# A change to a kernel

A Trainium2 kernel in raw Bass. Each change is traced through the code before it is run; then its result is given, and at the end why.

## The inputs

The reference program's inputs, by name, type and shape:

~~~text
x: float32 [32, 112, 256]
ctx_1024: float32 [32, 375, 256]
g_xattn: float32 [1]
g_ffn: float32 [1]
L0_xattn_Wq: float32 [64, 256]
L0_xattn_bq: float32 [64]
L0_xattn_Wk: float32 [64, 256]
L0_xattn_bk: float32 [64]
L0_xattn_Wv: float32 [256, 256]
L0_xattn_bv: float32 [256]
L0_ffn_Wr: float32 [256, 8]
L0_ffn_norm_w: float32 [8, 256]
L0_ffn_Wg: float32 [8, 256, 512]
L0_ffn_Wu: float32 [8, 256, 512]
L0_ffn_Wd: float32 [8, 512, 256]
L0_ffn_f_norm: float32 [256]
L0_ffn_fWg: float32 [256, 128]
L0_ffn_fWu: float32 [256, 128]
L0_ffn_fWd: float32 [128, 256]
~~~

## The kernel

This version passes the check below. Parts that the changes do not touch are left out, as marked.

~~~python
import numpy as np
import concourse.bass as bass
from concourse import mybir
from contextlib import ExitStack
F32 = mybir.dt.float32
F32R = mybir.dt.float32r
I32 = mybir.dt.int32
U32 = mybir.dt.uint32
ALU = mybir.AluOpType
ACT = mybir.ActivationFunctionType
AX = mybir.AxisListType
B, S, H, C = 32, 112, 256, 375
KC = C // 3
QK = 64
E, F, FB = 8, 512, 128
# ... lines 16 to 18 left out
G = 4
UNIT = 256
COLS = E * CAP // 128
FCOLS = 32
TABLE = COLS + FCOLS
# ... lines 24 to 30 left out
        self.engine, self.sem, self.n = engine, sem, 0
    def put(self, ins):
        ins.then_inc(self.sem, 1)
        self.n += 1
    def link(self, ins):
        self.put(ins)
        self.engine.wait_ge(self.sem, self.n)
    def wait(self):
        self.engine.wait_ge(self.sem, self.n)
# ... lines 40 to 44 left out
def settle(engine, sem):
    engine.sem_inc(sem, 1)
class Counts:
    def __init__(self, engine, j):
        self.engine, self.j, self.kept = engine, j, {}
    def __call__(self, a, c):
        if isinstance(self.j, int):
            return a * self.j + c
        if (a, c) not in self.kept:
            self.kept[a, c] = self.engine.snap(self.j * a + c)
        return self.kept[a, c]
    def wait(self, sem, a, c):
        v = self(a, c)
        if not isinstance(v, int) or v > 0:
            self.engine.wait_ge(sem, v)
def build(nc, x, ctx_rows, g2, wqT, bq, wkT, bk, wvT, bv, wr, norms, wg, wu, wd, fwg, fwu, fwd, out):
    stack = ExitStack()
    with stack:
        def sb(name, shape, dt=F32):
            return stack.enter_context(nc.sbuf_tensor(name, shape, dt))
# ... lines 65 to 68 left out
        before = sb("before", [S, S])
        ones = sb("ones", [128, 128])
# ... lines 71 to 73 left out
        iota_f = sb("iota_f", [128, 128])
        rev8 = sb("rev8", [S, E])
        ids = sb("ids", [S, G])
        ids_i = sb("ids_i", [S, G], I32)
        dummy_i = sb("dummy_i", [128, 2], I32)
        dummy_f = sb("dummy_f", [128, 2])
        zeros = sb("zeros", [128, 2 * H])
        exph = sb("exph", [S, 1])
        gates = sb("gates", [128, 2])
        tg = sb("tg", [128, 2])
        wq_sb = sb("wq_sb", [128, 2, QK])
        wk_sb = sb("wk_sb", [128, 2, QK])
        wv_sb = sb("wv_sb", [128, 2, H])
# ... lines 87 to 93 stand in the diff
        mv1 = sb("mv1", [S, 2, 2])
        arg1 = sb("arg1", [S, 2, 1])
        rs1 = sb("rs1", [S, 2, 1])
        y_sb = sb("y_sb", [S, 2, H])
        yT = sb("yT", [128, 2, S])
        ctxT = sb("ctxT", [128, 2, C])
        kpT = sb("kpT", [QK, C])
# ... lines 101 to 107 stand in the diff
        arg3 = sb("arg3", [S, 2, 3])
        rs3 = sb("rs3", [S, 2, 3])
        ab = sb("ab", [S, 2, 3])
        h_sb = sb("h_sb", [S, 2, H])
        zs = sb("zs", [KC, S])
        inv_t = sb("inv_t", [S, 2, 1])
        base = sb("base", [S, 2, H])
# ... lines 115 to 125 left out
        carry2 = sb("carry2", [S, E2], F32R)
# ... lines 127 to 141 left out
        lc_i = sb("lc_i", [S, 2, G * 3], I32)
        lc = sb("lc", [S, 2, G * 3])
        hot_lo = sb("hot_lo", [S, G * 3, 128], F32R)
        hot_col = sb("hot_col", [S, G * 3, TABLE], F32R)
        table = sb("table", [128, TABLE])
        gidx_f = sb("gidx_f", [128, TABLE])
        gidx = sb("gidx", [128, TABLE], I32)
        empty = sb("empty", [128, TABLE])
        sidx = sb("sidx", [128, TABLE], I32)
# ... lines 151 to 176 left out
        hw = sb("hw", [128, 4, H])
# ... lines 178 to 181 left out
        yo = sb("yo", [128, 2, H])
        bank = [stack.enter_context(nc.psum_tensor(f"bank{i}", [128, 512], F32)) for i in range(8)]
        ps_c0, ps_c1 = bank[0], bank[1]
        ps_q, ps_k, ps_s, ps_v, ps_o, ps_r = bank[2:8]
        r_logit = ps_r[0:S, 0:E]
# ... lines 187 to 198 stand in the diff
        ctx_in = [sem(f"ctx_in{i}") for i in range(4)]
        h_out = [sem(f"h_out{i}") for i in range(2)]
        base_out = [sem(f"base_out{i}") for i in range(2)]
        hg_in = [sem(f"hg_in{i}") for i in range(2)]
        added = [sem(f"added{i}") for i in range(2)]
# ... lines 204 to 209 left out
        LAST = B // G - 1
        N_CONST = 8
        def groups(engine, body, between=None, before_tail=None, first=0, loop=(2, 7), last=LAST + 3):
            for j in range(first, loop[0]):
                body(j)
            if between:
                between()
            with engine.Fori(loop[0], loop[1]) as j:
                body(j)
            if before_tail:
                before_tail()
            for j in range(loop[1], last):
                body(j)
        def there(j, k, off):
            return not isinstance(j, int) or 0 <= G * j + k + off < B
        def group_there(j, off):
            return not isinstance(j, int) or 0 <= j + off <= LAST
        block = stack.enter_context(nc.Block())
        @block.sync
        def _(sp):
            with nc.allow_non_contiguous_dma(reason="small constants"):
# ... lines 231 to 237 stand in the diff
            def load_ctx(ctx_row, slot):
                sp.dma_start(ctx_sb[0:S, slot],
                             ctx_rows[bass.ds(ctx_row, 3 * S), :].rearrange("(p c) d -> p c d", c=3)).then_inc(ctx_in[slot], 16)
                sp.dma_start(ctx_sb[S:KC, slot],
                             ctx_rows[bass.ds(ctx_row + 3 * S, C - 3 * S), :].rearrange("(p c) d -> p c d", c=3)).then_inc(ctx_in[slot], 16)
            load_x(0, 0)
            load_ctx(0, 0)
            sp.dma_start(wq_sb[:], wqT.rearrange("(k p) d -> p k d", p=128)).then_inc(s["const_in"], 16)
            sp.dma_start(wk_sb[:], wkT.rearrange("(k p) d -> p k d", p=128)).then_inc(s["const_in"], 16)
            sp.dma_start(wr_sb[:], wr.rearrange("(k p) d -> p k d", p=128)).then_inc(s["const_in"], 16)
            load_x(S, 1)
            load_ctx(C, 1)
            load_x(2 * S, 2)
            load_ctx(2 * C, 2)
            sp.wait_ge(s["c_gp"], 1)
            sp.dma_start(out[N:N + DUMMY, :].rearrange("(p c) d -> p (c d)", c=2), zeros[:]).then_inc(s["fill_out"], 16)
            def load_gate_up(src_g, src_u, src_n, width):
                sp.dma_start(raw_g[:, :, 0:width], src_g).then_inc(s["raw_gu"], 16)
                sp.dma_start(raw_u[:, :, 0:width], src_u).then_inc(s["raw_gu"], 16)
                with nc.allow_non_contiguous_dma(reason="8 B of a norm's weights per row"):
                    sp.dma_start(raw_n[:], src_n).then_inc(s["raw_gu"], 16)
# ... lines 259 to 262 left out
            def expert_down(e):
                sp.dma_start(raw_d[:], wd[bass.ds(e, 1)].rearrange("o (k p) d -> p (o k) d", p=128)).then_inc(s["raw_dn"], 16)
            def steps(j):
                n = Counts(sp, j)
                for k in range(4):
                    if there(j, k, 3):
                        n.wait(s["av_ps"], 4, k)
                        load_ctx(G * C * j + (k + 3) * C, (k + 3) % 4)
                        n.wait(s["x1_ok"], 4, k)
                        load_x(G * S * j + (k + 3) * S, (k + 3) % 4)
                    if there(j, k, -1):
# ... lines 274 to 276 left out
                        sp.dma_start(payload[bass.ds(row, S), 0:H], h_sb[:, p, :]).then_inc(h_out[p], 16)
                        n.wait(s["base_ok"], 4, k)
                        sp.dma_start(out[bass.ds(row, S), :], base[:, p, :]).then_inc(base_out[p], 16)
                    if k == 0 and group_there(j, -2):
                        n.wait(s["wd_ok"], 1, -1)
                        with nc.allow_non_contiguous_dma(reason="64 B of weights per token"):
                            sp.dma_start(payload[bass.ds(G * S * (j - 2), G * S), H:PAY].rearrange("(g p) c -> p g c", g=G),
                                         extra[:]).then_inc(s["ext_out"], 16)
            def weights(e):
                if not isinstance(e, int) or e > 0:
                    sp.wait_ge(s["gu_split"], e)
                expert_gate_up(e)
                if not isinstance(e, int) or e > 0:
                    sp.wait_ge(s["wd_split"], e)
                expert_down(e)
            steps(0)
            weights(0)
            groups(sp, steps, before_tail=lambda: weights(1), first=1)
            with sp.Fori(2, E) as e:
                weights(e)
            sp.wait_ge(s["gu_split"], E)
            load_gate_up(fwg.rearrange("(k p) f -> p k f", p=128), fwu.rearrange("(k p) f -> p k f", p=128), norms[:, E, :], FB)
            sp.wait_ge(s["wd_split"], E)
            sp.dma_start(raw_d[:, 0, :], fwd).then_inc(s["raw_dn"], 16)
            for p in range(2):
                sp.wait_ge(base_out[p], 16 * B // 2)
        @block.gpsimd
        def _(pool):
            own = Chain(pool, s["pool_own"])
# ... lines 306 to 312 stand in the diff
            own.put(gp.memset(extra[:], 0.0))
            own.put(gp.memset(table[:], 0.0))
            own.put(gp.memset(cnt2[:].bitcast(F32), 0.0))
            own.put(gp.memset(carry[:].bitcast(F32), 0.0))
            own.put(gp.memset(carry2[:].bitcast(F32), 0.0))
            own.link(gp.memset(zeros[:], 0.0))
            own.put(gp.affine_select(out=ident[:], in_=ones[:], compare_op=ALU.is_equal, fill=0.0, base=0,
                                     pattern=[[-1, 128]], channel_multiplier=1))
            own.link(gp.affine_select(out=before[:], in_=ones[0:S, 0:S], compare_op=ALU.is_gt, fill=0.0, base=0,
                                      pattern=[[1, S]], channel_multiplier=-1))
            pool.sem_inc(s["c_gp"], 1)
# ... lines 324 to 329 stand in the diff
                    if there(j, k, 2):
                        p = k % 2
                        n.wait(s["st1"], 4, k + 3)
                        settle(pool, s["settled"])
                        own.link(gp.tensor_scalar(arg1[:, p, :], mv1[:, p, 1:2], 1.0, LN_EPS, ALU.mult, ALU.add))
                        gp.tensor_tensor(rs1[:, p, :], arg1[:, p, :], exph[:], ALU.pow).then_inc(s["rs1_ok"], 1)
                    if there(j, k, 0):
                        n.wait(s["z_ok"], 4, k + 1)
# ... lines 338 to 343 stand in the diff
                        settle(pool, s["settled"])
                        own.link(gp.tensor_scalar(arg3[:, p, 0:1], mv2[:, p, 1:2], 1.0 + RMS_EPS, RMS_EPS * LN_EPS, ALU.mult, ALU.add))
                        gp.tensor_tensor(rs3[:, p, 0:1], arg3[:, p, 0:1], exph[:], ALU.pow).then_inc(s["rs3_ok"], 1)
                        own.link(gp.tensor_scalar(arg3[:, p, 1:2], mv2[:, p, 1:2], 1.0, LN_EPS, ALU.mult, ALU.add))
                        own.link(gp.tensor_tensor(rs3[:, p, 1:2], arg3[:, p, 1:2], exph[:], ALU.pow))
                        n.wait(s["rs3_ok"], 4, k)
                        own.put(gp.tensor_tensor(rs3[:, p, 2:3], arg3[:, p, 0:1], rs3[:, p, 0:1], ALU.mult))
                        own.put(gp.tensor_tensor(ab[:, p, 2:3], mv2[:, p, 0:1], rs3[:, p, 1:2], ALU.mult))
                        own.link(gp.tensor_scalar(ab[:, p, 0:1], rs3[:, p, 1:2], tg[0:S, 1:2], 1.0, ALU.mult, ALU.add))
                        own.link(gp.tensor_scalar(ab[:, p, 1:2], ab[:, p, 2:3], tg[0:S, 1:2], -1.0, ALU.mult, ALU.mult))
                        n.wait(s["inv_rd"], 4, k - 2)
                        gp.tensor_tensor(inv_t[:, p, :], rs3[:, p, 1:2], rs3[:, p, 2:3], ALU.mult).then_inc(s["inv_ok"], 1)
# ... lines 356 to 361 stand in the diff
                own.link(gp.tensor_scalar(arg1[:, t, :], mv1[:, t, 1:2], 1.0, LN_EPS, ALU.mult, ALU.add))
                gp.tensor_tensor(rs1[:, t, :], arg1[:, t, :], exph[:], ALU.pow).then_inc(s["rs1_ok"], 1)
            own.restart()
            groups(pool, steps)
            pool.wait_ge(s["plan_ok"], 1)
            pool.wait_ge(s["ext_out"], 16 * (B // G))
            pool.wait_ge(s["fill_out"], 16)
# ... lines 369 to 374 stand in the diff
                for i in range(2):
                    gp.indirect_dma_start(out=hg[:, i, :], out_offset=None, in_=payload,
                                          in_offset=bass.IndirectOffsetOnAxis(ap=gidx_now[:, i:i + 1], axis=0)).then_inc(hg_in[i], 16)
            def ahead(u, parity):
                col = pool.value_load(ucol[0:1, bass.ds(u + 1, 1)], min_val=0, max_val=TABLE - 2)
                pool.wait_ge(s["wi_ok"], pool.snap(u + 1))
                settle(pool, s["settled"])
                gp.tensor_tensor(hw[:, bass.ds(parity * 2, 2), :], hg[:, :, 0:H], wi_next[:].unsqueeze(2).to_broadcast([128, 2, H]),
                                 ALU.mult).then_inc(s["hw_ok"], 1)
                pool.wait_ge(s["hw_ok"], pool.snap(u + 1))
                pool.wait_ge(s["gT_ps"], pool.snap(u + 1))
                gather(u + 1, col)
            def scatter(u):
                pool.wait_ge(s["yo_ok"], pool.snap(u + 2))
                own.link(gp.tensor_copy(sidx_now[:], sidx_u[:, bass.ds(u, 1), :].rearrange("p o c -> p (o c)")))
                for i in range(2):
                    gp.indirect_dma_start(out=out, out_offset=bass.IndirectOffsetOnAxis(ap=sidx_now[:, i:i + 1], axis=0),
                                          in_=yo[:, i, :], in_offset=None, compute_op=ALU.add).then_inc(added[i], 16)
# ... lines 393 to 399 left out
            with pool.Fori(1, n_units) as g:
# ... lines 401 to 405 left out
                pool.sem_inc(s["yo_free"], 1)
# ... lines 407 to 410 left out
                pool.wait_ge(hg_in[i], pool.snap(n_units * 16 + 32))
        @block.scalar
        def _(act_e):
            sc = nc.scalar
            act_e.wait_ge(s["const_in"], 16 * N_CONST)
# ... lines 416 to 424 stand in the diff
                sc.activation(yT[:], ps_q[:, 0:2 * S].rearrange("p (k q) -> p k q", k=2), ACT.Copy).then_inc(s["yT_ok"], 1)
            def proj(n, k, off):
                c = k + off + 1
                n.wait(s["kp_ps"], 4, c)
                sc.activation(kpT[:], ps_k[0:QK, 0:C], ACT.Identity, bias=bk_sb[:]).then_inc(s["kp_ok"], 1)
                n.wait(s["qp_ps"], 4, c)
                sc.activation(qpT[:], ps_q[0:QK, 2 * S:3 * S], ACT.Identity, bias=bq_sb[:]).then_inc(s["qp_ok"], 1)
            def steps(j):
                n = Counts(act_e, j)
                for k in range(4):
                    if there(j, k, 0):
                        n.wait(s["s_ps"], 4, k + 1)
                        n.wait(s["zs_ok"], 4, k - 1)
                        sc.activation(z_sb[:, k % 2], ps_s[0:KC, 0:3 * S].rearrange("p (c q) -> p c q", c=3),
                                      ACT.Sigmoid, scale=1.0 / float(np.sqrt(QK))).then_inc(s["z_ok"], 1)
                    if there(j, k, -2):
                        n.wait(s["hT_ps"], 4, k - 1)
                        sc.activation(hT[:], ps_v[:, 2 * S:4 * S].rearrange("p (k q) -> p k q", k=2), ACT.Copy).then_inc(s["hT_ok"], 1)
                    if k == 2 and group_there(j, -1):
                        n.wait(s["top_ok"], 1, 0)
                        sc.activation(sg[:, 0, :], expo[:], ACT.Sigmoid)
                        sc.activation(sg[:, 1, :], expo[:], ACT.Sigmoid, scale=-1.0).then_inc(s["ex_ok"], 1)
                    if there(j, k, 0):
                        n.wait(s["av_ps"], 4, k + 1)
                        sc.activation(avT[:], ps_v[:, 0:2 * S].rearrange("p (k q) -> p k q", k=2), ACT.Copy).then_inc(s["av_ok"], 1)
# ... lines 450 to 457 left out
            def split_gate_up(q, count):
                act_e.wait_ge(s["raw_gu"], count(48))
                for k in range(2):
                    sc.activation(wg_sb[q][:, 0, k, :], raw_g[:, k, :], ACT.Copy, scale=raw_n[:, k:k + 1])
                    last = sc.activation(wu_sb[q][:, 0, k, :], raw_u[:, k, :], ACT.Copy, scale=raw_n[:, k:k + 1])
                last.then_inc(s["gu_hi"], 1)
            def split_down(q, count):
                act_e.wait_ge(s["raw_dn"], count(16))
                sc.activation(wd_sb[q][:, 0], raw_d[:], ACT.Copy).then_inc(s["wd_hi"], 1)
            def split_first():
# ... lines 468 to 470 left out
            act_e.wait_ge(s["plan_ok"], 1)
            def next_hT(u1):
                act_e.wait_ge(s["gT_ps"], u1)
                sc.activation(hgT[:, 0, :], bank[0][:], ACT.Copy).then_inc(s["gT_hi"], 1)
            def unit(g, ft):
                g1 = act_e.snap(g + 1)
                def upper(f):
                    act_e.wait_ge(prod_ok[f], g1)
                    sc.activation(act[:, 0, f, :], prod[:, f, :], ACT.Copy).then_inc(hi_ok[f], 1)
                for f in range(ft):
                    act_e.wait_ge(gate_ps[f], g1)
                    sc.activation(gel[:, f, :], bank[1 + f % 2][:, 0:UNIT], ACT.Gelu).then_inc(gel_ok[f], 1)
# ... lines 483 to 502 left out
        def _(dve):
            own = Chain(dve, s["dve_own"])
            v = nc.vector
            dve.sem_inc(s["yo_ok"], 1)
# ... lines 507 to 511 left out
            own.link(v.tensor_copy(iota_f[:], iota_i[:]))
            own.put(v.tensor_scalar(rev8[:], iota_f[0:S, 0:E], -1.0, float(E), ALU.mult, ALU.add))
            dve.wait_ge(s["c_tanh"], 3)
            own.put(v.tensor_copy(extra[:, :, E:E + 1], tg[0:S, 1:2].unsqueeze(1).to_broadcast([S, G, 1])))
            own.wait()
            dve.sem_inc(s["c_dve"], 1)
            def stats1(n, k, off):
                slot, p = (k + off) % 4, (k + off) % 2
                n.wait(x_in[slot], 16, 16 * ((k + off) // 4 + 1))
                own.link(v.bn_stats(stat1[:, p, :], x_sb[:, slot, :]))
                v.bn_aggr(mv1[:, p, :], stat1[:, p, :]).then_inc(s["st1"], 1)
            def normal1(n, k, off):
                slot, p = (k + off) % 4, (k + off) % 2
# ... lines 525 to 533 stand in the diff
                src = logit
                for i in range(2):
                    mx = m12[:, i, :].unsqueeze(2).to_broadcast([S, G, E])
                    own.link(v.tensor_tensor(eq[:], src[:], mx, ALU.is_equal))
                    own.link(v.tensor_tensor(eq[:], eq[:], rev, ALU.mult))
                    own.link(v.tensor_reduce(out=mi3[:, :, i], in_=eq[:], axis=AX.X, op=ALU.max))
                    own.link(v.tensor_tensor(oh[:, :, i, :], rev, mi3[:, :, i:i + 1].to_broadcast([S, G, E]), ALU.is_equal))
                    if i == 0:
                        own.link(v.scalar_tensor_tensor(rest[:], oh[:, :, 0, :], -1e30, logit[:], ALU.mult, ALU.add))
# ... lines 543 to 548 left out
                v.tensor_tensor(cnt[:], oh[:, :, 0, :], oh[:, :, 1, :], ALU.add).then_inc(s["top_ok"], 1)
# ... lines 550 to 552 left out
            def one_pos(n, src, psem, rsem, dst):
                n.wait(s[psem], 1, 0)
                v.tensor_tensor(pm[:], oh[:], src.unsqueeze(2).to_broadcast([S, G, 2, E]), ALU.mult).then_inc(s[rsem], 1)
                n.wait(s[rsem], 1, 0)
                own.link(v.tensor_reduce(out=dst, in_=pm[:], axis=AX.X, op=ALU.add))
            def overflow(n):
                own.link(v.tensor_scalar(drop[:], pos[:], float(CAP), None, ALU.is_ge))
                own.link(v.tensor_reduce(out=ovf[:], in_=drop[:], axis=AX.X, op=ALU.max))
                own.link(v.tensor_scalar(keep[:], ovf[:], -1.0, 1.0, ALU.mult, ALU.add))
                own.put(v.tensor_copy(cnt2[:, :, E:E + 1], ovf[:].unsqueeze(2)))
                v.tensor_tensor(cnt2[:, :, 0:E], cnt[:].bitcast(F32), keep[:].unsqueeze(2).to_broadcast([S, G, E]),
                                ALU.mult).then_inc(s["cnt2_ok"], 1)
                own.wait()
                n.wait(s["cnt2_ok"], 1, 0)
            def slots(n):
                own.put(v.tensor_scalar(pen[:, :, 0:2], ovf[:].unsqueeze(2).to_broadcast([S, G, 2]), 16384.0, float(E * CAP), ALU.mult, ALU.add))
                own.put(v.tensor_scalar(pen[:, :, 2:3], keep[:].unsqueeze(2), 16384.0, float(E * CAP), ALU.mult, ALU.add))
                own.link(v.scalar_tensor_tensor(cpos[:], mi3[:], -float(CAP), cpos[:], ALU.mult, ALU.add))
# ... lines 571 to 577 stand in the diff
                exv = ex[:].rearrange("p (g e) -> p g e", e=E)
                own.put(v.tensor_tensor(wnum[:], exv, cnt2[:, :, 0:E].bitcast(F32), ALU.mult))
                own.link(v.tensor_reduce(out=den[:, 0, :], in_=exv, axis=AX.X, op=ALU.add))
                own.link(v.reciprocal(den[:, 1, :], den[:, 0, :]))
# ... lines 582 to 615 stand in the diff
                    if k == 3 and group_there(j, -1):
                        n.wait(s["pos2_ps"], 1, 0)
                        own.put(v.tensor_copy(cpos[:, :, 2:3], r_pos2[:, :, E:E + 1]))
                        one_pos(n, r_pos2[:, :, 0:E], "pos2_ps", "pos2_rd", cpos[:, :, 0:2])
                    if there(j, k, 2):
                        normal1(n, k, 2)
                    if there(j, k, -1):
                        n.wait(s["rs3_ok"], 4, k)
                        n.wait(h_out[p], 32, 16 * ((k - 1) // 2))
                        v.tensor_scalar(h_sb[:, p, :], x1[:, p, :], mv2[:, p, 0:1], rs3[:, p, 0:1],
                                        ALU.subtract, ALU.mult).then_inc(s["h_ok"], 1)
                    if k == 2 and group_there(j, -1):
                        carry_on(carry, cnt, E, None, n)
# ... lines 629 to 658 stand in the diff
                for k in range(2):
                    own.put(v.scalar_tensor_tensor(wg_sb[q][:, 1, k, :], raw_g[:, k, :], raw_n[:, k:k + 1],
                                                   wg_sb[q][:, 0, k, :].bitcast(F32), ALU.mult, ALU.subtract))
                    last = v.scalar_tensor_tensor(wu_sb[q][:, 1, k, :], raw_u[:, k, :], raw_n[:, k:k + 1],
                                                  wu_sb[q][:, 0, k, :].bitcast(F32), ALU.mult, ALU.subtract)
                    if k == 0:
                        own.put(last)
                own.wait()
                last.then_inc(s["gu_split"], 1)
            def split_down(q, count):
                dve.wait_ge(s["wd_hi"], count)
                v.tensor_tensor(wd_sb[q][:, 1], raw_d[:], wd_sb[q][:, 0].bitcast(F32), ALU.subtract).then_inc(s["wd_split"], 1)
            def split_first():
# ... lines 672 to 684 stand in the diff
            own.link(v.tensor_scalar(nun[:], tot_i[:], 1.0, None, ALU.max))
            own.put(v.memset(cum[:], 0.0))
            own.wait()
            for e in range(E + 1):
                own.link(v.tensor_tensor(cum[:, e + 1:e + 2], cum[:, e:e + 1], nun[:, e:e + 1], ALU.add))
            own.put(v.tensor_copy(cum_i[:], cum[:]))
            own.put(v.tensor_scalar(step8[:], nun[:, 0:E], -2.0, float(CAP // 128), ALU.mult, ALU.add))
            own.link(v.tensor_tensor(begun[:], iota_f[:, 0:UNITS].unsqueeze(2).to_broadcast([128, UNITS, E + 1]),
                                     cum[:, 1:E + 2].unsqueeze(1).to_broadcast([128, UNITS, E + 1]), ALU.is_ge))
            own.link(v.tensor_tensor(ucol3[:], begun[:, :, 0:E], step8[:].unsqueeze(1).to_broadcast([128, UNITS, E]), ALU.mult))
            own.link(v.tensor_reduce(out=ucol_f[:], in_=ucol3[:], axis=AX.X, op=ALU.add))
            own.link(v.scalar_tensor_tensor(ucol[:], iota_f[:, 0:UNITS], 2.0, ucol_f[:], ALU.mult, ALU.add))
# ... lines 697 to 703 stand in the diff
                own.link(v.tensor_tensor(w9[:], hg[:, :, H:W_FB + 1], uhot[:, bass.ds(u, 1), :].to_broadcast([128, 2, E + 1]), ALU.mult))
                own.put(v.tensor_reduce(out=w_next[:], in_=w9[:], axis=AX.X, op=ALU.add))
                own.link(v.tensor_reduce(out=w_exp[:], in_=w9[:, :, 0:E], axis=AX.X, op=ALU.add))
                v.tensor_tensor(wi_next[:], w_exp[:], hg[:, :, W_INV], ALU.mult).then_inc(s["wi_ok"], 1)
            def next_hT(u1):
                dve.wait_ge(s["gT_hi"], u1)
                v.tensor_tensor(hgT[:, 1, :], bank[0][:], hgT[:, 0, :].bitcast(F32), ALU.subtract).then_inc(s["gT_ok"], 1)
            def unit(g, ft):
                g1 = dve.snap(g + 1)
                g2 = dve.snap(g + 2)
                def product(f):
                    dve.wait_ge(gel_ok[f], g1)
                    dve.wait_ge(up_ps[f], g1)
                    v.tensor_tensor(prod[:, f, :], gel[:, f, :], bank[3 + f % 2][:, 0:UNIT], ALU.mult).then_inc(prod_ok[f], 1)
# ... lines 718 to 728 left out
                dve.wait_ge(s["yo_free"], g1)
                dve.wait_ge(s["hw_ok"], g1)
# ... lines 731 to 738 left out
                ins.then_inc(s["yo_ok"], 1)
                dve.wait_ge(s["yo_ok"], g2)
# ... lines 741 to 761 left out
        def _(pe):
            t = nc.tensor
            def mm(o, l, r, first, last):
                return t.matmul(o, l, r, start=first, stop=last)
            def transposes(n, k, off):
                slot, p, c = (k + off) % 4, (k + off) % 2, k + off + 1
                n.wait(ctx_in[slot], 32, 32 * ((k + off) // 4 + 1))
                for h, bk_ in enumerate((ps_c0, ps_c1)):
                    n.wait(s[f"c{h}_ok"], 4, c - 1)
                    for i in range(3):
                        last = t.transpose(bk_[:, i * KC:(i + 1) * KC], ctx_sb[:, slot, i, h * 128:(h + 1) * 128], ident[0:KC, 0:KC])
                    last.then_inc(s[f"c{h}_ps"], 1)
                n.wait(s["y_ok"], 4, c)
                n.wait(s["qp_ok"], 4, c - 1)
                for h in range(2):
                    last = t.transpose(ps_q[:, h * S:(h + 1) * S], y_sb[:, p, h * 128:(h + 1) * 128], ident[0:S, 0:S])
                last.then_inc(s["yT_ps"], 1)
            def projections(n, k, off):
                c = k + off + 1
                n.wait(s["c0_ok"], 4, c)
                n.wait(s["c1_ok"], 4, c)
                n.wait(s["kp_ok"], 4, c - 1)
                for h in range(2):
                    last = mm(ps_k[0:QK, 0:C], wk_sb[:, h, :], ctxT[:, h, :], h == 0, h == 1)
                last.then_inc(s["kp_ps"], 1)
                n.wait(s["yT_ok"], 4, c)
                for h in range(2):
                    last = mm(ps_q[0:QK, 2 * S:3 * S], wq_sb[:, h, :], yT[:, h, :], h == 0, h == 1)
                last.then_inc(s["qp_ps"], 1)
            def ranks(n, dst, counts, total, n_e, ok, ps):
                n.wait(s[ok], 1, 0)
                mm(dst, before_r[:], counts[:], True, False)
# ... lines 794 to 799 stand in the diff
                    if there(j, k, 0):
                        n.wait(s["kp_ok"], 4, k + 1)
                        n.wait(s["qp_ok"], 4, k + 1)
                        n.wait(s["z_ok"], 4, k)
                        for i in range(3):
                            last = mm(ps_s[0:KC, i * S:(i + 1) * S], kpT[:, i * KC:(i + 1) * KC], qpT[:], True, True)
                        last.then_inc(s["s_ps"], 1)
                    if there(j, k, -2):
                        p = k % 2
                        n.wait(s["h_ok"], 4, k - 1)
                        n.wait(s["av_ok"], 4, k if there(j, k, -1) else k - 1)
                        for h in range(2):
                            last = t.transpose(ps_v[:, (2 + h) * S:(3 + h) * S], h_sb[:, p, h * 128:(h + 1) * 128], ident[0:S, 0:S])
                        last.then_inc(s["hT_ps"], 1)
                    if there(j, k, -1):
                        p = (k - 1) % 2
# ... lines 816 to 824 stand in the diff
                        n.wait(s["hT_ok"], 4, k - 1)
                        for h in range(2):
                            for i in range(3):
                                last = mm(ps_v[:, h * S:(h + 1) * S], ctx_sb[:, slot, i, h * 128:(h + 1) * 128],
                                          z_sb[:, k % 2, i, :], i == 0, i == 2)
# ... lines 830 to 850 stand in the diff
                        if k == 3 and group_there(j, -1):
                            n.wait(s["pos2_rd"], 1, 0)
# ... lines 853 to 858 stand in the diff
            pe.wait_ge(s["c_tanh"], 3)
            n = Counts(pe, 0)
            transposes(n, -2, 2)
# ... lines 862 to 869 stand in the diff
                    pe.wait_ge(hg_in[i], u16)
                    for h in range(2):
                        last = t.transpose(bank[0][:, h * UNIT + i * 128:h * UNIT + (i + 1) * 128],
                                           hg[:, i, h * 128:(h + 1) * 128], ident[:])
                last.then_inc(s["gT_ps"], 1)
            def unit(g, e1, ft, q):
                g1 = pe.snap(g + 1)
                parts = ((0, 0), (0, 1), (1, 0))
                pe.wait_ge(s["gT_ok"], g1)
                for f in range(ft):
                    for w, bk_, done, read in ((wg_sb[q], bank[1 + f % 2], gate_ps[f], gel_ok), (wu_sb[q], bank[3 + f % 2], up_ps[f], prod_ok)):
                        if f >= 2:
                            pe.wait_ge(read[f - 2], g1)
                        for h in range(2):
                            for a, b in parts:
                                last = mm(bk_[:, 0:UNIT], w[:, a, h, f * 128:(f + 1) * 128], hgT[:, b, h * UNIT:(h + 1) * UNIT],
                                          h == 0 and (a, b) == (0, 0), h == 1 and (a, b) == (1, 0))
                        last.then_inc(done, 1)
                pe.wait_ge(s["yo_ok"], g1)
                pe.wait_ge(s["wd_split"], e1)
                for f in range(ft):
                    pe.wait_ge(act_ok[f], g1)
                    for i in range(2):
                        for a, b in parts:
                            last = mm(bank[5 + i][:, 0:H], act[:, a, f, i * 128:(i + 1) * 128], wd_sb[q][:, b, f, :],
                                      f == 0 and (a, b) == (0, 0), f == ft - 1 and (a, b) == (1, 0))
                    if f == ft - 1:
                        last.then_inc(s["dn_ps"], 1)
# ... lines 898 to 900 left out
            with pe.Fori(0, E // 2) as i2:
                for q in range(2):
# ... lines 903 to 905 left out
                    pe.wait_ge(s["gu_split"], e1)
# ... lines 907 to 911 left out
            pe.wait_ge(s["gu_split"], E + 1)
# ... lines 913 to 940 left out
~~~

## The check

Each version is built for the chip and then run in the instruction-level simulator with its race detector on. The run must end, and the outputs must be finite and agree with the reference within bounds. A version can fail by a data race, a semaphore race, a deadlock, NaN or inf, wrong values, a read of memory that it has not written, or a refusal by the build. The simulator fills memory that was never written with NaN and refuses most reads of bytes that still belong to an earlier tile. The race detector takes semaphore waits and drains, with what follows from them, as order. Queue order serves between TensorE's matmuls and transposes, except in the row-tile case below; on another engine it does not order a compute instruction's write after an earlier compute instruction's read, whatever the distance. It also counts as data races, when nothing orders them, two engines on one PSUM bank and 32-partition quadrant, reads included; two matmuls from different row tiles of one tiling mode into one bank and quadrant; and two Pool instructions in which different Q7 cores both read or both write the same 16 partitions, the cores being counted from each operand's start partition. A wait on an engine's compute instruction covers its earlier compute instructions. Most reads of SBUF or PSUM bytes last written under another tensor's name are refused, padding included.

## Change 1, to the kernel above

~~~diff
--- before.py
+++ after.py
@@ -87,7 +87,7 @@
         wr_sb = sb("wr_sb", [128, 2, E])
         bq_sb = sb("bq_sb", [QK, 1])
         bk_sb = sb("bk_sb", [QK, 1])
-        bv_sb = sb("bv_sb", [S, H])
+        bv_sb = sb("bv_sb", [KC, H])
         x_sb = sb("x_sb", [S, 4, H])
         ctx_sb = sb("ctx_sb", [KC, 4, 3, H])
         stat1 = sb("stat1", [S, 2, 6])
@@ -101,7 +101,6 @@
         qpT = sb("qpT", [QK, S])
         z_sb = sb("z_sb", [KC, 2, 3, S])
         avT = sb("avT", [128, 2, S])
-        xb = sb("xb", [S, 2, H])
         x1 = sb("x1", [S, 2, H])
         stat2 = sb("stat2", [S, 2, 6])
         mv2 = sb("mv2", [S, 2, 2])
@@ -187,12 +186,12 @@
         r_pos = ps_r[0:S, 32:32 + G * E].rearrange("p (g e) -> p g e", e=E)
         r_pos2 = ps_r[0:S, 64:64 + G * E2].rearrange("p (g e) -> p g e", e=E2)
         r_tab = ps_r[:, 128:128 + TABLE]
-        r_tot = ps_r[:, 256:256 + E + 2]
+        r_tot = ps_s[:, 0:E + 2]
         names = ("const_in wts_in w_aff c_gp c_dve c_tanh dve_own act_own pool_own "
                  "st1 rs1_ok y_ok yT_ps c0_ps c1_ps yT_ok c0_ok c1_ok kp_ps qp_ps kp_ok qp_ok s_ps z_ok "
                  "av_ps av_ok o_ps x1_ok st2 rs3_ok h_ok base_ok zs_ok inv_ok inv_rd hT_ps hT_ok lg_ps lg_ok "
-                 "top_ok ex_ok pos_ps pos_rd cnt2_ok pos2_ps pos2_rd wd_ok hot_ok tab_ps tab_ok ext_out "
-                 "tot_ps plan_ok fill_out raw_gu raw_dn gu_hi gu_split wd_hi wd_split gT_ps gT_hi gT_ok wi_ok hw_ok yo_ok yo_free "
+                 "top_ok ex_ok pos_ps pos_rd cnt2_ok pos2_ps pos2_rd wd_ok lc_ok hlo_ok hot_ok carried tab_ps tab_ok ext_out "
+                 "tot_ps plan_ok rows_ok fill_out raw_gu raw_dn gu_hi gu_split wd_hi wd_split gT_ps gT_hi gT_ok wi_ok hw_ok yo_ok yo_free "
                  "dn_ps settled").split()
         s = {n: sem(n) for n in names}
         x_in = [sem(f"x_in{i}") for i in range(4)]
@@ -231,7 +230,7 @@
                 sp.dma_start(gates[:], g2.rearrange("(o a) -> o a", o=1).to_broadcast([128, 2])).then_inc(s["const_in"], 16)
                 sp.dma_start(bq_sb[:], bq.rearrange("(p o) -> p o", o=1)).then_inc(s["const_in"], 16)
                 sp.dma_start(bk_sb[:], bk.rearrange("(p o) -> p o", o=1)).then_inc(s["const_in"], 16)
-                sp.dma_start(bv_sb[:], bv.rearrange("(o a) -> o a", o=1).to_broadcast([S, H])).then_inc(s["const_in"], 16)
+                sp.dma_start(bv_sb[:], bv.rearrange("(o a) -> o a", o=1).to_broadcast([KC, H])).then_inc(s["const_in"], 16)
             sp.dma_start(wv_sb[:], wvT.rearrange("(k p) d -> p k d", p=128)).then_inc(s["const_in"], 16)
             def load_x(row, slot):
                 sp.dma_start(x_sb[:, slot, :], x[bass.ds(row, S), :]).then_inc(x_in[slot], 16)
@@ -306,7 +305,7 @@
             gp = nc.gpsimd
             own.put(gp.memset(ones[:], 1.0))
             own.put(gp.iota(iota_i[:], [[1, 128]], 0, 0))
-            own.put(gp.iota(ids_i[:], [[S, G]], 1, 1))
+            own.put(gp.iota(ids_i[:], [[S, G]], 1 - G * S, 1))
             own.put(gp.iota(dummy_i[:], [[128, 2]], N + 1, 1))
             own.put(gp.memset(exph[:], -0.5))
             own.put(gp.memset(mi3[:], 0.0))
@@ -324,6 +323,12 @@
             pool.sem_inc(s["yo_free"], 1)
             pool.sem_inc(s["dn_ps"], 1)
             pool.wait_ge(s["c_tanh"], 3)
+            def hot_rows(n, half):
+                n.wait(s["lc_ok"], 1, -1)
+                part = 3 * G // 2
+                gp.tensor_tensor(hot_lo[:, half * part:(half + 1) * part, :], iota_f[0:S, :].unsqueeze(1).to_broadcast([S, part, 128]),
+                                 lc[:, 0, half * part:(half + 1) * part].unsqueeze(2).to_broadcast([S, part, 128]),
+                                 ALU.is_equal).then_inc(s["hlo_ok"], 1)
             def steps(j):
                 n = Counts(pool, j)
                 for k in range(4):
@@ -338,6 +343,8 @@
                         n.wait(s["o_ps"], 4, k)
                         own.link(gp.tensor_tensor(zs[:], z_sb[:, k % 2, 0, :], z_sb[:, k % 2, 1, :], ALU.add))
                         gp.tensor_tensor(zs[:], zs[:], z_sb[:, k % 2, 2, :], ALU.add).then_inc(s["zs_ok"], 1)
+                    if k == 0 and group_there(j, -2) and not there(j, k, -1):
+                        hot_rows(n, 0)
                     if there(j, k, -1):
                         p = (k - 1) % 2
                         n.wait(s["st2"], 4, k)
@@ -356,6 +363,10 @@
                         n.wait(base_out[p], 32, 16 * ((k - 1) // 2))
                         settle(pool, s["settled"])
                         gp.tensor_scalar(base[:, p, :], x1[:, p, :], ab[:, p, 0:1], ab[:, p, 1:2], ALU.mult, ALU.add).then_inc(s["base_ok"], 1)
+                        if k == 0 and group_there(j, -2):
+                            hot_rows(n, 0)
+                    if k == 0 and group_there(j, -2):
+                        hot_rows(n, 1)
                 own.restart()
             for t in range(2):
                 pool.wait_ge(s["st1"], t + 1)
@@ -369,6 +380,7 @@
             for p in range(2):
                 pool.wait_ge(h_out[p], 16 * B // 2)
                 pool.wait_ge(base_out[p], 16 * B // 2)
+            pool.wait_ge(s["rows_ok"], 1)
             def gather(u, col):
                 own.put(gp.tensor_copy(sidx_u[:, bass.ds(u, 1), :].rearrange("p o c -> p (o c)"), sidx[:, bass.ds(col, 2)]))
                 own.link(gp.tensor_copy(gidx_now[:], gidx[:, bass.ds(col, 2)]))
@@ -416,9 +428,11 @@
             sc.activation(tg[:], gates[:], ACT.Tanh).then_inc(s["c_tanh"], 1)
             act_e.wait_ge(s["c_tanh"], 1)
             sc.activation(wv_sb[:], wv_sb[:], ACT.Copy, scale=tg[:, 0:1]).then_inc(s["c_tanh"], 1)
-            sc.activation(bv_sb[:], bv_sb[:], ACT.Copy, scale=tg[0:S, 0:1]).then_inc(s["c_tanh"], 1)
+            sc.activation(bv_sb[:], bv_sb[:], ACT.Copy, scale=tg[0:KC, 0:1]).then_inc(s["c_tanh"], 1)
             def head(n, k, off):
                 c = k + off + 1
+                n.wait(s["c0_ps"], 4, c)
+                sc.activation(ctxT[:, 0, :], ps_c0[:, 0:C], ACT.Copy).then_inc(s["c0_ok"], 1)
                 n.wait(s["c1_ps"], 4, c)
                 sc.activation(ctxT[:, 1, :], ps_c1[:, 0:C], ACT.Copy).then_inc(s["c1_ok"], 1)
                 n.wait(s["yT_ps"], 4, c)
@@ -525,9 +539,6 @@
                 n.wait(s["rs1_ok"], 4, k + off + 1)
                 v.tensor_scalar(y_sb[:, p, :], x_sb[:, slot, :], mv1[:, p, 0:1], rs1[:, p, :],
                                 ALU.subtract, ALU.mult).then_inc(s["y_ok"], 1)
-            def ctx_half(n, k, off):
-                n.wait(s["c0_ps"], 4, k + off + 1)
-                v.tensor_copy(ctxT[:, 0, :], ps_c0[:, 0:C]).then_inc(s["c0_ok"], 1)
             def top2():
                 rev = rev8[:].unsqueeze(1).to_broadcast([S, G, E])
                 own.link(v.tensor_reduce(out=m12[:, 0, :], in_=logit[:], axis=AX.X, op=ALU.max))
@@ -571,7 +582,8 @@
                 own.link(v.tensor_tensor(slot_i[:].rearrange("p (g c) -> p g c", c=3), cpos[:], pen[:], ALU.add))
                 own.put(v.tensor_single_scalar(lc_i[:, 0, :], slot_i[:], 127, ALU.bitwise_and))
                 own.link(v.tensor_single_scalar(lc_i[:, 1, :], slot_i[:], 7, ALU.logical_shift_right))
-                own.link(v.tensor_copy(lc[:], lc_i[:]))
+                v.tensor_copy(lc[:], lc_i[:]).then_inc(s["lc_ok"], 1)
+            def weights(n):
                 n.wait(s["ex_ok"], 1, 0)
                 own.link(v.reciprocal(ex[:], sg[:, 1, :]))
                 own.link(v.tensor_tensor(ex[:], ex[:], sg[:, 0, :], ALU.mult))
@@ -582,34 +594,39 @@
                 own.link(v.tensor_scalar(den[:, 0, :], den[:, 1, :], tg[0:S, 1:2], None, ALU.mult))
                 v.tensor_tensor(extra[:, :, 0:E], wnum[:], den[:, 0, :].unsqueeze(2).to_broadcast([S, G, E]),
                                 ALU.mult).then_inc(s["wd_ok"], 1)
-            def hots(n):
-                for i in range(G * 3):
-                    own.put(v.tensor_scalar(hot_lo[:, i, :], iota_f[0:S, :], lc[:, 0, i:i + 1], None, ALU.is_equal))
+            def hots(n, part):
+                for i in part:
                     ins = v.tensor_scalar(hot_col[:, i, :], iota_f[0:S, 0:TABLE], lc[:, 1, i:i + 1], ids[:, i // 3:i // 3 + 1],
                                           ALU.is_equal, ALU.mult)
                     if i < G * 3 - 1:
                         own.put(ins)
                     else:
                         ins.then_inc(s["hot_ok"], 1)
-                own.wait()
-                n.wait(s["hot_ok"], 1, -1)
+            def add_table(n):
+                n.wait(s["tab_ps"], 1, -1)
+                v.tensor_tensor(table[:], table[:], r_tab, ALU.add).then_inc(s["tab_ok"], 1)
+            def next_ids(n):
+                own.link(v.tensor_scalar(ids[:], ids[:], float(G * S), None, ALU.add))
             def steps(j):
                 n = Counts(dve, j)
+                tail = isinstance(j, int) and j > LAST
                 for k in range(4):
                     if there(j, k, 2):
                         stats1(n, k, 2)
                     if there(j, k, -1):
                         p, slot = (k - 1) % 2, (k - 1) % 4
                         n.wait(s["o_ps"], 4, k)
-                        own.link(v.scalar_tensor_tensor(xb[:, p, :], bv_sb[:], ps_o[0:S, H:H + 1], x_sb[:, slot, :], ALU.mult, ALU.add))
                         n.wait(s["base_ok"], 4, k - 2)
-                        v.tensor_tensor(x1[:, p, :], ps_o[0:S, 0:H], xb[:, p, :], ALU.add).then_inc(s["x1_ok"], 1)
+                        v.tensor_tensor(x1[:, p, :], ps_o[0:S, 0:H], x_sb[:, slot, :], ALU.add).then_inc(s["x1_ok"], 1)
                         n.wait(s["x1_ok"], 4, k)
                         own.link(v.bn_stats(stat2[:, p, :], x1[:, p, :]))
                         v.bn_aggr(mv2[:, p, :], stat2[:, p, :]).then_inc(s["st2"], 1)
-                    if k == 1 and group_there(j, -2):
-                        n.wait(s["tab_ps"], 1, -1)
-                        v.tensor_tensor(table[:], table[:], r_tab, ALU.add).then_inc(s["tab_ok"], 1)
+                        if k == 0 and tail:
+                            n.wait(s["lc_ok"], 1, -1)
+                            next_ids(n)
+                            hots(n, range(0, 4))
+                    if k == 1 and group_there(j, -2) and not tail:
+                        add_table(n)
                     if k == 2 and group_there(j, -1):
                         one_pos(n, r_pos, "pos_ps", "pos_rd", pos[:])
                         overflow(n)
@@ -629,30 +646,37 @@
                     if k == 3 and group_there(j, -1):
                         slots(n)
                         carry_on(carry2, cnt2, E2, None, n)
-                    if k == 0 and group_there(j, -2):
-                        hots(n)
-                        own.link(v.tensor_scalar(ids[:], ids[:], float(G * S), None, ALU.add))
+                        if tail:
+                            dve.sem_inc(s["carried"], 1)
+                            dve.wait_ge(s["lc_ok"], B // G)
+                            next_ids(n)
+                            hots(n, range(3 * G))
+                        weights(n)
+                    if k == 0 and group_there(j, -2) and not tail:
+                        n.wait(s["lc_ok"], 1, -1)
+                        next_ids(n)
+                        hots(n, range(3 * G))
                     if there(j, k, -2):
                         p = k % 2
                         n.wait(s["inv_ok"], 4, k - 1)
                         v.tensor_copy(inv_g[:, (k - 2) % 4:(k - 2) % 4 + 1], inv_t[:, p, :]).then_inc(s["inv_rd"], 1)
                         n.wait(s["lg_ps"], 4, k - 1)
                         v.tensor_copy(logit[:, (k - 2) % 4, :], r_logit).then_inc(s["lg_ok"], 1)
-                    if there(j, k, 2):
-                        ctx_half(n, k, 2)
+                        if k == 0 and tail:
+                            hots(n, range(4, 3 * G))
                     if k == 1 and group_there(j, -1):
                         n.wait(s["lg_ok"], 4, k - 1)
                         n.wait(s["inv_rd"], 4, k - 1)
                         n.wait(s["ext_out"], 16, -16)
                         top2()
+                        if tail:
+                            add_table(n)
                 own.restart()
             n = Counts(dve, 0)
             stats1(n, -2, 2)
             stats1(n, -1, 2)
             normal1(n, -2, 2)
             normal1(n, -1, 2)
-            ctx_half(n, -2, 2)
-            ctx_half(n, -1, 2)
             own.restart()
             def split_gate_up(q, count):
                 dve.wait_ge(s["gu_hi"], count)
@@ -672,13 +696,7 @@
                 split_gate_up(0, 1)
                 split_down(0, 1)
                 own.restart()
-            groups(dve, steps, between=split_first)
-            dve.wait_ge(s["tab_ok"], B // G)
-            own.put(v.tensor_scalar(gidx[:], table[:], 1.0, -1.0, ALU.max, ALU.add))
-            own.link(v.tensor_scalar(empty[:], table[:], 0.0, None, ALU.is_equal))
-            own.link(v.tensor_tensor(empty[:].rearrange("p (u c) -> p u c", c=2), empty[:].rearrange("p (u c) -> p u c", c=2),
-                                     dummy_f[:].unsqueeze(1).to_broadcast([128, TABLE // 2, 2]), ALU.mult))
-            own.put(v.scalar_tensor_tensor(sidx[:], table[:], -1.0, empty[:], ALU.add, ALU.add))
+            groups(dve, steps, between=split_first, last=LAST + 2)
             dve.wait_ge(s["tot_ps"], 1)
             own.link(v.tensor_scalar(tot_i[:], r_tot[:, 0:E + 1], float(UNIT - 1), None, ALU.add))
             own.link(v.tensor_single_scalar(tot_i[:], tot_i[:], 8, ALU.logical_shift_right))
@@ -697,7 +715,15 @@
             dve.sem_inc(s["plan_ok"], 1)
             own.put(v.tensor_scalar(uhot[:, :, 0:1], begun[:, :, 0:1], -1.0, 1.0, ALU.mult, ALU.add))
             own.link(v.tensor_tensor(uhot[:, :, 1:E + 1], begun[:, :, 0:E], begun[:, :, 1:E + 1], ALU.subtract))
+            add_table(Counts(dve, LAST + 2))
+            dve.wait_ge(s["tab_ok"], B // G)
+            own.put(v.tensor_scalar(gidx[:], table[:], 1.0, -1.0, ALU.max, ALU.add))
+            own.link(v.tensor_scalar(empty[:], table[:], 0.0, None, ALU.is_equal))
+            own.link(v.tensor_tensor(empty[:].rearrange("p (u c) -> p u c", c=2), empty[:].rearrange("p (u c) -> p u c", c=2),
+                                     dummy_f[:].unsqueeze(1).to_broadcast([128, TABLE // 2, 2]), ALU.mult))
+            own.put(v.scalar_tensor_tensor(sidx[:], table[:], -1.0, empty[:], ALU.add, ALU.add))
             own.restart()
+            dve.sem_inc(s["rows_ok"], 1)
             def weights_of(u, u16):
                 for i in range(2):
                     dve.wait_ge(hg_in[i], u16)
@@ -794,6 +820,12 @@
                 for i in range(G - 1):
                     mm(dst[:, i + 1:G, :], ones_r[:, 0:S], counts[:, i, :].unsqueeze(1).to_broadcast([S, G - 1 - i, n_e]), False, False)
                 mm(dst, ones_r[:, 0:S], total[:, 0:n_e].unsqueeze(1).to_broadcast([S, G, n_e]), False, True).then_inc(s[ps], 1)
+            def table_part(n):
+                n.wait(s["hot_ok"], 1, -1)
+                n.wait(s["hlo_ok"], 2, -2)
+                for i in range(3 * G):
+                    last = mm(r_tab, hot_lo[:, i, :], hot_col[:, i, :], i == 0, i == 3 * G - 1)
+                last.then_inc(s["tab_ps"], 1)
             def steps(j):
                 n = Counts(pe, j)
                 for k in range(4):
@@ -816,9 +848,9 @@
                         n.wait(s["av_ok"], 4, k)
                         n.wait(s["x1_ok"], 4, k - 1)
                         for h in range(2):
-                            mm(ps_o[0:S, 0:H], avT[:, h, :], wv_sb[:, h, :], h == 0, h == 1)
+                            mm(ps_o[0:S, 0:H], avT[:, h, :], wv_sb[:, h, :], h == 0, False)
                         n.wait(s["zs_ok"], 4, k)
-                        mm(ps_o[0:S, H:H + 1], zs[:], ones[0:KC, 0:1], True, True).then_inc(s["o_ps"], 1)
+                        mm(ps_o[0:S, 0:H], zs[:], bv_sb[:], False, True).then_inc(s["o_ps"], 1)
                     if there(j, k, 0):
                         slot = k % 4
                         n.wait(s["z_ok"], 4, k + 1)
@@ -830,21 +862,21 @@
                         last.then_inc(s["av_ps"], 1)
                     if k > 0 and group_there(j, -2 if k == 1 else -1):
                         n.wait(s["lg_ok"], 4, min(k - 2, B - 4 * j) if isinstance(j, int) else k - 2)
-                    if k == 1 and group_there(j, -2):
-                        n.wait(s["hot_ok"], 1, -1)
-                        for i in range(3 * G):
-                            last = mm(r_tab, hot_lo[:, i, :], hot_col[:, i, :], i == 0, i == 3 * G - 1)
-                        last.then_inc(s["tab_ps"], 1)
+                    if k == 1 and group_there(j, -2) and j != LAST + 1:
+                        table_part(n)
                     if k == 2 and group_there(j, -1):
                         ranks(n, r_pos, cnt, carry, E, "top_ok", "pos_ps")
                     if k == 3 and group_there(j, -1):
                         ranks(n, r_pos2, cnt2, carry2, E2, "cnt2_ok", "pos2_ps")
+                        if j == LAST + 1:
+                            pe.wait_ge(s["carried"], 1)
+                            mm(r_tot[:, 0:E + 1], ones[0:S, :], carry2[:, 0:E + 1].bitcast(F32), True, True).then_inc(s["tot_ps"], 1)
                     if there(j, k, 1):
                         projections(n, k, 1)
                     if there(j, k, -2):
                         n.wait(s["hT_ok"], 4, k - 1)
                         n.wait(s["lg_ok"], 4, k - 2)
-                        if k == 1 and group_there(j, -2):
+                        if k == 1 and group_there(j, -2) and j != LAST + 1:
                             n.wait(s["tab_ok"], 1, -1)
                         if k == 2 and group_there(j, -1):
                             n.wait(s["pos_rd"], 1, 0)
@@ -853,6 +885,10 @@
                         for h in range(2):
                             last = mm(r_logit, hT[:, h, :], wr_sb[:, h, :], h == 0, h == 1)
                         last.then_inc(s["lg_ps"], 1)
+                    if j == LAST + 1 and k == 1:
+                        pe.wait_ge(s["lg_ok"], B)
+                        table_part(n)
+                        pe.wait_ge(s["tab_ok"], LAST)
                     if there(j, k, 2):
                         transposes(n, k, 2)
             pe.wait_ge(s["c_dve"], 1)
@@ -862,8 +898,6 @@
             projections(n, -1, 1)
             transposes(n, -1, 2)
             groups(pe, steps)
-            pe.wait_ge(s["tab_ok"], B // G)
-            mm(r_tot[:, 0:E + 1], ones[0:S, :], carry2[:, 0:E + 1].bitcast(F32), True, True).then_inc(s["tot_ps"], 1)
             pe.wait_ge(s["plan_ok"], 1)
             def next_hT(u16):
                 for i in range(2):
~~~

### Trace

1. The hunks, in order.
- `bv_sb` goes from [S, H] to [KC, H]; its DMA broadcast and its tanh scaling follow.
- `xb` is removed; `x1` becomes `ps_o + x_sb`.
- `r_tot` moves from `ps_r` (bank 7) to `ps_s` (bank 4).
- New semaphores are `lc_ok hlo_ok carried rows_ok`.
- `ids_i` starts at `1 - G*S`, and `next_ids` now runs before `hots`.
- Pool gets `hot_rows`, in two halves, and waits for `rows_ok`.
- ACT `head` takes over the copy of `ps_c0` into `ctxT[:, 0]`; the DVE's `ctx_half` disappears from the prologue and from `steps`.
- `slots` is split, `weights` moves, `add_table` and the tail are rearranged, and the DVE's groups end at `last=LAST + 2`.
- PE accumulates `zs.T @ bv_sb` into `ps_o`, gains `table_part`, and moves the total.

2. Is the bias matmul equal to the old bias? `zs` is [125, 112] and `bv_sb` is [125, 256] with equal rows. The sum over 125 partitions gives rowsum(zs)·bv, the old product. The group opens at `h == 0`, stays open with `False, False`, and closes with the third matmul. Nothing else starts in bank 6 in between. `pe.wait_ge(s["c_tanh"], 3)` precedes, so the scaled `bv_sb` is visible. Closed.

3. Does `x1` lose an order with the link on `xb`? `x1[:, p]` was last read by `h_sb` on the DVE two tokens back and by Pool's `base`. `n.wait(s["base_ok"], 4, k - 2)` covers Pool. The DVE read is covered by the `own.link(v.bn_stats(stat2...))` of the token between. `x_sb` is released by `x1_ok`, which is now incremented by its last reader. Closed.

4. Is `ctxT[:, 0]` safe on ACT? `head` waits `c0_ps >= c`, copies, and increments `c0_ok`; PE's `projections` waits `c0_ok >= c`. The write after the previous projection's read has the same position as the write of `ctxT[:, 1]` two lines below; the order of `proj` and `head` calls is in left-out lines 450 to 457. Bank 0 is rewritten by PE only after `c0_ok >= c - 1`. The data path of `c0` itself shows no fault.

5. The removed block also took a wait from the DVE: `n.wait(s["c0_ps"], 4, k + off + 1)`. Did another access rely on it? The DVE's `normal1` writes `y_sb[:, p, :]`, and its only own wait is `n.wait(s["rs1_ok"], 4, k + off + 1)`. PE's `transposes` reads `y_sb[:, p, ...]` into `ps_q` and increments `yT_ps`; `normal1` has no wait for `yT_ps`. So writing token t+2 over token t's buffer needs an order from elsewhere.

6. Middle trip, t = 4j+k. Before `normal1(n, k, 2)` the DVE waits `o_ps >= t`. PE increments `o_ps` to t in its step t, after the transposes of token t, which were issued in step t-2. A wait on that matmul covers earlier PE instructions. For t = 1: `o_ps >= 1` comes from PE step 1, after the prologue's `transposes(n, -1, 2)`, which reads `y_sb[:, 1]`. Ordered for t ≥ 1.

7. First trip, t = 0, j = 0, k = 0. In the DVE's `steps(0)`:
- `stats1(n, 0, 2)` waits `x_in[2] >= 16`.
- `there(0, 0, -1)` is false, since -1 < 0, so there is no `o_ps` wait.
- `group_there(0, -2)` is false, so there are no `hots`.
- `normal1(n, 0, 2)` has p = 0 and waits `rs1_ok >= 3`, then writes `y_sb[:, 0, :]`.
PE's prologue `transposes(n, -2, 2)` has p = 0, c = 1 and reads `y_sb[:, 0, ...]` after `y_ok >= 1`.

8. Can `rs1_ok >= 3` carry an order from PE? Its third increment is Pool's `rs1` at j = 0, k = 0, behind `n.wait(s["st1"], 4, 3)`, `settle` and `own.link`. `st1` is the DVE's own. Pool's earlier waits there are `c_tanh` (ACT, from `const_in`) and `st1` 1 and 2. `x_in[2]` is filled by `load_x(2 * S, 2)` in SP's prologue, before any wait on PE. None of these follows a PE instruction. `own.restart()` touches the DVE's chain; its body is left out, but it is built with only the engine and that engine's semaphore.

9. What ordered it before? The DVE's prologue ended with `ctx_half(n, -1, 2)`, waiting `c0_ps >= 2`. PE increments `c0_ps` to 2 in `transposes(n, -1, 2)`, after the `ps_q` transposes of `transposes(n, -2, 2)`. MATMULs complete in program order, as the Trainium skill's TensorE page states, so the read of `y_sb[:, 0]` was done. With both `ctx_half` calls gone, this edge has no replacement. Finding: PE's read of token 0 in `y_sb[:, 0]` and the DVE's write of token 2 there are unordered, a data race. If the DVE runs ahead, values go wrong too, since PE first has to wait for `ctx_in[0]` and do six transposes.

10. Remaining places, briefly.
- `r_tot` in bank 4: ACT's last read gives `z_ok`, which PE has waited on. Closed.
- `hot_lo`: `hlo_ok` gains two per group, and `n.wait(s["hlo_ok"], 2, -2)` at j = 2 asks for 2. The next write waits `lc_ok`, which the DVE raises after `add_table` for the previous group in the steady loop, hence after PE's read. Closed.
- `ids`: -447+p+112g plus 448 gives 1+p+112g at the first group, as before.
- `gidx` and `sidx` are completed after `tab_ok`; Pool's `rows_ok` wait precedes `gather`, and the body of the preceding `own.restart()` is in left-out code.
- In the tail, PE raises the total after `carried`, and `table_part` for group LAST waits `lc_ok` work already issued. No cycle shows in the printed lines.

11. Weighing: the race of steps 7 to 9 lies in the first trip, and holds on every schedule for a detector that, for these two instructions, takes only waits and drains, with what follows from them, as order. Nothing found before it stops the run. The forecast is a data race on `y_sb`, ahead of any wrong value.

Verdict before the run: it fails with a data race (chance of passing: 6 in 100).

### Result

The version was refused by the build.

~~~text
AssertionError: tensor_tensor on nc.gpsimd: is_equal with in0 dt.float32, in1 dt.float32 and out dt.float32r has no Pool-engine datapath: with a floating-point out the Pool engine runs only pow, or add, subtract and mult on floating-point inputs (neuron-cc: NCC_IBIR766 "the Pool engine only supports pow/add/subtract/mult for float TensorTensor", or NCC_IXCG966 / NCC_IXCG083 when in0 is a 32- or 64-bit integer); use nc.vector.tensor_tensor
  line 376, in _: groups(pool, steps)
  line 217, in groups: body(j)
  line 367, in steps: hot_rows(n, 0)
  line 329, in hot_rows: gp.tensor_tensor(hot_lo[:, half * part:(half + 1) * part, :], iota_f[0:S, :].unsqueeze(1).to_broadcast([S, part, 128]),
~~~

## Trying a fix

The message stops the build at the first `hot_rows(n, 0)`, called from Pool's `steps`. Its `gp.tensor_tensor` compares `iota_f` with `lc` by `ALU.is_equal`, both float32, into `hot_lo`, float32r. With a floating-point out, Pool's two-tensor form runs only pow, add, subtract and mult. The change moved this comparison from twelve DVE `tensor_scalar` calls into two Pool `tensor_tensor` calls. A repair needs twelve equality rows on Pool and one `hlo_ok` increment per half, so that PE's count of two per group holds. The one-tensor form, with `lc` as a [S, 1] scalar, keeps the work on Pool. The refusal also hid the race of step 9 on `y_sb`; `normal1` needs a wait for PE's read two tokens back.

~~~diff
--- before.py
+++ after.py
@@ -327,7 +327,7 @@
                 n.wait(s["lc_ok"], 1, -1)
                 part = 3 * G // 2
-                gp.tensor_tensor(hot_lo[:, half * part:(half + 1) * part, :], iota_f[0:S, :].unsqueeze(1).to_broadcast([S, part, 128]),
-                                 lc[:, 0, half * part:(half + 1) * part].unsqueeze(2).to_broadcast([S, part, 128]),
-                                 ALU.is_equal).then_inc(s["hlo_ok"], 1)
+                for i in range(half * part, (half + 1) * part):
+                    last = gp.tensor_scalar(hot_lo[:, i, :], iota_f[0:S, :], lc[:, 0, i:i + 1], None, ALU.is_equal)
+                last.then_inc(s["hlo_ok"], 1)
             def steps(j):
                 n = Counts(pool, j)
@@ -538,4 +538,5 @@
                 slot, p = (k + off) % 4, (k + off) % 2
                 n.wait(s["rs1_ok"], 4, k + off + 1)
+                n.wait(s["yT_ps"], 4, k + off - 1)
                 v.tensor_scalar(y_sb[:, p, :], x_sb[:, slot, :], mv1[:, p, 0:1], rs1[:, p, :],
                                 ALU.subtract, ALU.mult).then_inc(s["y_ok"], 1)
~~~

The refused form is gone, and the last row of each half raises `hlo_ok`, which covers the five rows before it. For token T, `yT_ps >= T - 1` says that PE has read token T - 2 in `y_sb`; PE gets there without token T, so no cycle arises. The main risk is that Pool's `tensor_scalar` also refuses `is_equal` or a float32r out. A second is a race in the rearranged tail that rests on left-out lines. Passing is somewhat likelier than not. Chance of passing: 66 in 100.

The patched version was refused by the build.

~~~text
ValueError: Cannot take boolean of RuntimeValue at compile time! Try & or | instead
  line 788, in build: @block.tensor
  line 901, in _: groups(pe, steps)
  line 217, in groups: body(j)
  line 889, in steps: if j == LAST + 1 and k == 1:
~~~

### A second try, on top of the first

The first refusal is gone: the build now passes Pool's `hot_rows` and stops in PE's `steps`, at a second fault of the change that the first one hid. `groups` calls `body(j)` inside `engine.Fori(2, 7)`, where j is a RuntimeValue. At k = 0 of that trip the line `if j == LAST + 1 and k == 1:` compares it first, and Python's `and` asks for a boolean of the result. The same slip stands at three more places: two conditions end in `j != LAST + 1`, and the k == 3 block has `if j == LAST + 1:`. With LAST = 7, trip 8 only occurs unrolled, so the test is decidable when building. The DVE's `tail` already guards itself with `isinstance(j, int)`; one such flag in PE's `steps` mends all four.

~~~diff
--- before.py
+++ after.py
@@ -830,4 +830,5 @@
             def steps(j):
                 n = Counts(pe, j)
+                tail = isinstance(j, int) and j == LAST + 1
                 for k in range(4):
                     if there(j, k, 0):
@@ -864,5 +865,5 @@
                     if k > 0 and group_there(j, -2 if k == 1 else -1):
                         n.wait(s["lg_ok"], 4, min(k - 2, B - 4 * j) if isinstance(j, int) else k - 2)
-                    if k == 1 and group_there(j, -2) and j != LAST + 1:
+                    if k == 1 and group_there(j, -2) and not tail:
                         table_part(n)
                     if k == 2 and group_there(j, -1):
@@ -870,5 +871,5 @@
                     if k == 3 and group_there(j, -1):
                         ranks(n, r_pos2, cnt2, carry2, E2, "cnt2_ok", "pos2_ps")
-                        if j == LAST + 1:
+                        if tail:
                             pe.wait_ge(s["carried"], 1)
                             mm(r_tot[:, 0:E + 1], ones[0:S, :], carry2[:, 0:E + 1].bitcast(F32), True, True).then_inc(s["tot_ps"], 1)
@@ -878,5 +879,5 @@
                         n.wait(s["hT_ok"], 4, k - 1)
                         n.wait(s["lg_ok"], 4, k - 2)
-                        if k == 1 and group_there(j, -2) and j != LAST + 1:
+                        if k == 1 and group_there(j, -2) and not tail:
                             n.wait(s["tab_ok"], 1, -1)
                         if k == 2 and group_there(j, -1):
@@ -887,5 +888,5 @@
                             last = mm(r_logit, hT[:, h, :], wr_sb[:, h, :], h == 0, h == 1)
                         last.then_inc(s["lg_ps"], 1)
-                    if j == LAST + 1 and k == 1:
+                    if tail and k == 1:
                         pe.wait_ge(s["lg_ok"], B)
                         table_part(n)
~~~

In the loop `tail` is False, so the steady trips get `table_part` and its `tab_ok` wait. Trip 8 takes the late table, and trip 9 the last one. The counts agree: six `add_table` calls in trips 2 to 7, one in trip 8 and one after the groups give `tab_ok` 8. The build may now reach the simulator for the first time, so a race in the tail or around left-out `carry_on` could still show. Passing is likelier than not. Chance of passing: 72 in 100.

The patched version passed the check.

The run confirms that Pool takes `is_equal` in the one-scalar form, that the four conditions now build, and that no race is left for the check; the patched version was not run on a chip. It cures both refusals and keeps the change, giving up only the two whole-half Pool instructions for twelve per group. No run tested the added `yT_ps` wait alone; past the first trip, `o_ps` already gave that order. A repair did not need to keep the equality rows on Pool, as the first try says: the message itself names `nc.vector.tensor_tensor`.

## Why change 1 failed

The first rule, on what Pool's two-tensor form may run with a floating-point output, comes from the message; before the change the comparison was a DVE `tensor_scalar`, which it does not limit.

The second fault has its own rule: where the trip number inside a `Fori` is a RuntimeValue, it has no value at build time, so a Python condition may not rest on it. Before the change, PE's printed conditions reached j through `group_there` and `there`, or through `isinstance(j, int)`, which settle it first.

On a chip. The build refuses this version, so no program exists and nothing reaches a chip.

The trace in hindsight. Step 10 went wrong. It visited `hot_lo`, counted `hlo_ok` and the reuse of the buffer, and wrote "Closed." It did not ask whether Pool may run `is_equal` on those operands. Engine, dtypes and operator were all printed, and so was a hint: the other `gp.tensor_tensor` calls printed use add, mult or pow. The hint was no proof, but it called for an open doubt.

Step 10 also passed over PE's new comparisons of j with `LAST + 1`, though the printed `groups` hands `body` the loop's own j. So step 11's "Nothing found before it stops the run" left two refusals unseen, and its forecast of a data race missed the result.

Steps 5 to 9 named a race on `y_sb[:, 0]`. Both refusals come before any simulation, so no run tested it. The finding is likely sound: in the first trip the printed lines order PE's read and the DVE's write in no other way. The patched version adds `n.wait(s["yT_ps"], 4, k + off - 1)`, which asks for 1 at the trip named.

To carry over. When a change moves an operation to Pool or turns a tensor_scalar into a tensor_tensor there, check the operator with the input and output dtypes before any ordering: a Pool tensor_tensor with floating-point output is limited to pow, add, subtract and mult, the last three on floating-point inputs. Then check that each new Python condition on a loop's trip number is settled when the kernel is built.
